# A change to a kernel

A Trainium2 kernel in raw Bass. Each change is traced through the code before it is run; then its result is given, and at the end why.

## The inputs

From the reference program:

~~~python
kernel_name = 'mk_conv_preact_d2_conv_nhwc256_r4_dc814e'
~~~

The reference program's inputs, by name, type and shape:

~~~text
x: float32 [32, 32, 32, 64]
L0_conv_q: float32 [2, 16]
L0_conv_Wk: float32 [64, 32]
L0_conv_Wv: float32 [64, 32]
L0_conv_Wmlp: float32 [32, 4]
L0_conv_alpha: float32 []
L0_conv_We: float32 [4, 3, 3, 64, 64]
L0_conv_be: float32 [4, 64]
L1_conv_t_in_w: float32 [256, 64]
L1_conv_t_conv_w: float32 [128, 4]
L1_conv_t_conv_b: float32 [128]
L1_conv_t_xproj_w: float32 [36, 128]
L1_conv_t_dt_w: float32 [128, 4]
L1_conv_t_dt_b: float32 [128]
L1_conv_t_A_log: float32 [128, 16]
L1_conv_t_D: float32 [128]
L1_conv_t_out_w: float32 [64, 128]
L1_conv_d_in_w: float32 [256, 64]
L1_conv_d_conv_w: float32 [128, 4]
L1_conv_d_conv_b: float32 [128]
L1_conv_d_xproj_w: float32 [36, 128]
L1_conv_d_dt_w: float32 [128, 4]
L1_conv_d_dt_b: float32 [128]
L1_conv_d_A_log: float32 [128, 16]
L1_conv_d_D: float32 [128]
L1_conv_d_out_w: float32 [64, 128]
~~~

## The kernel

This version passes the check below. Parts that the changes do not touch are left out, as marked.

~~~python
from contextlib import ExitStack
import concourse.bass as bass
from concourse import mybir
IMAGES, SIDE, CH = 32, 32, 64
HEADS, DIM_HEAD, EXPERTS, STEPS = 2, 16, 4, 3
PIX = SIDE * SIDE // 2
ROWS2 = SIDE // 2
INNER, STATES, TAPS = 128, 16, 4
SEQS = PIX // SIDE
UNITS = IMAGES * 4
MAIN, ANTI = 3 * 128, 3 * 64
PHASES = 2 * STEPS
PAD = TAPS - 1
WIDE = SIDE + PAD
def build(nc, x_in, wk, q, wvT, wmlp, alpha, we, be, mamba_w, out, mid_x, mid_n):
# ... lines 16 to 19 left out
    def sb(name, shape, dt=f32):
        return ctx.enter_context(nc.sbuf_tensor(name, shape, dt))
    def sem(name):
        return ctx.enter_context(nc.semaphore(name))
    with ctx:
# ... lines 25 to 83 left out
        with ExitStack() as setup_ctx:
# ... lines 85 to 111 left out
            def _(dve):
# ... lines 113 to 149 left out
                nc.vector.tensor_tensor(wk_sb[:], wk_sb[:], q_sb[:], ALU.mult).then_inc(dve_chain, 1)
# ... lines 151 to 153 left out
                for par in range(2):
                    rows = slice(64 * par, 64 * par + 64)
                    for n in range(HEADS):
                        at = 8 * par + 4 * n
# ... lines 158 to 165 left out
                for par in range(2):
                    rows = slice(64 * par, 64 * par + 64)
                    for n in range(HEADS):
                        at = 64 + 8 * par + 4 * n
# ... lines 170 to 205 left out
def stage1(nc, x_in, mid_x, norm_rows, c):
# ... lines 207 to 209 left out
    TEAM = 4
# ... lines 211 to 215 left out
    with ctx:
        def sb(name, shape, dt=f32):
            return ctx.enter_context(nc.sbuf_tensor(name, shape, dt))
        def sem(name):
            return ctx.enter_context(nc.semaphore(name))
        team, two = range(TEAM), range(2)
# ... lines 222 to 253 left out
        allowed = [sb(f"allowed_{g}", [128, TEAM, EXPERTS]) for g in two]
        penalty = [sb(f"penalty_{g}", [128, TEAM, EXPERTS]) for g in two]
        p_route = ctx.enter_context(nc.psum_tensor("p_route", [128, 512], f32))
        p_conv = [ctx.enter_context(nc.psum_tensor(f"p_conv{n}", [128, 512], f32)) for n in range(3)]
        p_modul = [ctx.enter_context(nc.psum_tensor(f"p_modul{b}", [128, 512], f32)) for b in two]
# ... lines 259 to 262 left out
        fresh_in = [sem(f"s1_fresh{g}") for g in two]
        x_loaded = [sem(f"s1_x_loaded{g}") for g in two]
        stored = [sem(f"s1_stored{g}") for g in two]
# ... lines 266 to 301 left out
        def ge(eng, s, value):
            if not isinstance(value, int) or value > 0:
                eng.wait_ge(s, value)
        def each_phase(eng, slot):
            for k in range(PHASES - 1):
                slot(0, k, False, True)
            with eng.Fori(0, BODIES - 1) as i:
                slot(i, PHASES - 1, True, True)
                for k in range(PHASES - 1):
                    slot(i + 1, k, True, True)
            slot(BODIES - 1, PHASES - 1, True, False)
        def norm_in_phase(i, k, before, after):
            if k == PHASES - 1:
                return (4 * i + 2, "in", 0) if after else None
            if k == 0:
                return (4 * i - 1 if before else 1, "in", 1)
            if k in (1, 2) and before:
                return (4 * i - 1 + k, "out", k - 1)
            return None
        def conv_taken(eng, i, k, a):
            if k < PHASES - 2:
                ge(eng, x_step, 16 * i + (4 * k + a + 1))
            else:
                ge(eng, x1_ready, 8 * i + (4 * (k - PHASES + 2) + a + 1))
        @block.sync
        def _(sp):
# ... lines 328 to 339 left out
            def turn(body):
                for g in two:
# ... lines 342 to 344 left out
            for g in two:
                fetch_fresh(0, g)
            sp.wait_ge(zeroed, ZEROS)
            for g in two:
                fetch(0, g)
            for g in two:
                sp.wait_ge(x_norm, g + 1)
                fetch_fresh(1, g)
            with sp.Fori(0, BODIES - 2) as i:
                for g in two:
# ... lines 355 to 358 left out
            for g in two:
                store(BODIES - 1, g)
            for g in two:
                sp.wait_ge(stored[g], 32 * TEAM * BODIES)
        @block.tensor
        def _(pe):
# ... lines 365 to 372 left out
            def score(i, k, a):
                g, t = k % 2, k // 2
                P = i * PHASES + k
                if a == 0:
                    ge(pe, parts_ready, P)
# ... lines 378 to 393 left out
            def modulation(P, a):
                pe.wait_ge(mod_w_ready, P + 1)
                ge(pe, padded_ready, 4 * P + a - 1)
                nc.tensor.matmul(p_modul[a % 2][:], mod_w[:, a, :], attn[:], start=True, stop=True).then_inc(modul_done, 1)
            def conv_main(i, k, a):
# ... lines 399 to 404 left out
                elif k:
                    conv_taken(pe, i, k - 1, a + 1)
                elif not isinstance(i, int) or i:
                    conv_taken(pe, i - 1, PHASES - 1, a + 1)
                for dx in range(3):
                    nc.tensor.matmul(bank[:], w_mixed[g][a][:, 0, dx, :], padded[g][a][:, :, dx:dx + SIDE],
                                     start=(dx == 0), stop=False)
            def conv_anti(i, k, a):
# ... lines 413 to 415 left out
                for dx in range(3):
                    mm = nc.tensor.matmul(bank[:], w_mixed[g][a][:, 1, dx, :], shifted[g][a][:, :, dx:dx + SIDE],
                                          start=False, stop=(dx == 2))
                mm.then_inc(conv_done, 1)
            def slot(i, k, before, after):
                norm = norm_in_phase(i, k, before, after)
                P = i * PHASES + k
                last = (i, k - 1) if k else (i - 1, PHASES - 1)
                runs_conv = k > 0 or before
                if runs_conv:
                    conv_main(*last, 0)
                score(i, k, TEAM - 1)
                swap(P)
                if norm:
                    group_mean(norm[0])
                if runs_conv:
                    conv_anti(*last, 0)
                total(P)
                if norm:
                    group_var(norm[0])
                if runs_conv:
                    conv_main(*last, 1)
                logits(P)
                modulation(P, 0)
                modulation(P, 1)
                if runs_conv:
                    conv_anti(*last, 1)
                    conv_main(*last, 2)
                modulation(P, 2)
                if runs_conv:
                    conv_anti(*last, 2)
                modulation(P, 3)
                if runs_conv:
                    conv_main(*last, 3)
                    conv_anti(*last, 3)
                if after:
                    for a in range(TEAM - 1):
                        score(*((i, k + 1) if k < PHASES - 1 else (i + 1, 0)), a)
# ... lines 454 to 459 left out
            each_phase(pe, slot)
# ... lines 461 to 468 left out
        def _(act):
# ... lines 470 to 479 left out
            def scale_experts(P, a):
                ge(act, w_ready, 4 * P + a - 1)
                b = a % 2
                nc.scalar.mul(mix0[b][:], c["we"][:, 0, :], wsel[:, a, 0:1]).then_inc(scaled, 1)
            def shift(P, g, a):
                ge(act, conv_done, 4 * (P - 2) + a + 1)
# ... lines 486 to 490 left out
            def slot(i, k, before, after):
                P, g = i * PHASES + k, k % 2
                norm = norm_in_phase(i, k, before, after)
                steps = 1 <= k <= PHASES - 2
                act.wait_ge(neg_top_ready, P + 1)
                ge(act, modul_done, 4 * P)
                nc.scalar.activation(attn[:], p_route[0:R, :], ACT.Exp, bias=neg_top[:],
                                     accum_out=parts[0:R, 1:2]).then_inc(exp_done, 1)
                if steps:
                    step_out(i, k - 1, 0)
                act.wait_ge(wexp_in, P + 1)
                nc.scalar.activation(prob[:], logit[:], ACT.Exp, scale=1.0 / 1.5).then_inc(wexp_done, 1)
                if norm:
                    group_root(norm[0])
                if steps:
                    step_out(i, k - 1, 1)
                act.wait_ge(wsel_ready, P + 1)
                scale_experts(P, 0)
                scale_experts(P, 1)
                if steps:
                    step_out(i, k - 1, 2)
                shift(P, g, 0)
                scale_experts(P, 2)
                shift(P, g, 1)
                if steps:
                    step_out(i, k - 1, 3)
                scale_experts(P, 3)
                shift(P, g, 2)
                shift(P, g, 3)
            group_root(0)
            act.wait_ge(zeroed, ZEROS)
            each_phase(act, slot)
# ... lines 523 to 525 left out
        def _(pool):
            for g in two:
                for a in team:
                    nc.gpsimd.memset(padded[g][a][:, :, 0:1], 0.0).then_inc(zeroed, 1)
                    nc.gpsimd.memset(padded[g][a][:, :, SIDE + 1:], 0.0).then_inc(zeroed, 1)
                    nc.gpsimd.memset(xn[g][a][:, :, 0:PAD], 0.0).then_inc(zeroed, 1)
        @block.vector
        def _(dve):
# ... lines 534 to 551 left out
            def norm_variance_in(n):
# ... lines 553 to 555 left out
                chain(nc.vector.tensor_tensor(gn[:, 2, :], gn[:, 1, :], gn[:, 1, :], ALU.mult))
# ... lines 557 to 560 left out
            def norm_apply(n, src, dst, finish):
                dve.wait_ge(gn_rs, n + 1)
                for src_r, dst_r in ((5, 8), (8, 9)):
                    chain(nc.vector.tensor_tensor(gn[:, 6, :], gn[:, src_r, :], gn[:, src_r, :], ALU.mult))
                    chain(nc.vector.tensor_tensor(gn[:, 6, :], gn[:, 6, :], gn[:, 3, :], ALU.mult))
                    chain(nc.vector.tensor_scalar(gn[:, 6, :], gn[:, 6, :], -0.5, 1.5, ALU.mult, ALU.add))
                    chain(nc.vector.tensor_tensor(gn[:, dst_r, :], gn[:, 6, :], gn[:, src_r, :], ALU.mult))
                for a in team:
                    to = dst[a][:] if finish is x_norm else dst[a][:, :, PAD:]
                    x = src[a][:] if finish is x_norm else src[a][:].rearrange("p (j w) -> p j w", w=SIDE)
                    o = nc.vector.tensor_scalar(to, x, gn[:, 0, a:a + 1], gn[:, 9, a:a + 1],
                                                ALU.subtract, ALU.mult)
# ... lines 573 to 587 left out
            def slot(i, k, before, after):
                g, t = k % 2, k // 2
                P = i * PHASES + k
                if k == PHASES - 1 and not isinstance(i, int):
# ... lines 592 to 594 left out
                elif k == PHASES - 1:
                    assert n_links[0] == LINKS, n_links[0]
                    n_links[0], n_links[1] = 0, (BODIES - 1) * LINKS + loop_start[0]
                norm = norm_in_phase(i, k, before, after)
# ... lines 599 to 605 left out
                elif k == 0 and before:
# ... lines 607 to 620 left out
                nc.vector.scalar_tensor_tensor(neg_top[:], top[0:R, :], -1.0, p_small[0:R, P_SWAP],
                                               ALU.mult, ALU.min).then_inc(neg_top_ready, 1)
                if 1 <= k <= 2 * (STEPS - 1):
                    chain(nc.vector.scalar_tensor_tensor(allowed[1 - g][:, :, 0:3], rank[:, :, 0:3], 0.5,
                                                         allowed[1 - g][:, :, 0:3], ALU.is_gt, ALU.mult))
                    chain(nc.vector.tensor_scalar(penalty[1 - g][:], allowed[1 - g][:], -1.0, 1e9, ALU.add, ALU.mult))
# ... lines 627 to 629 left out
                nc.vector.tensor_tensor_reduce(
                    out=scrap[:], in0=p_route[64:64 + R, :], in1=attn[:], scale=1.0, scalar=0.0,
                    op0=ALU.mult, op1=ALU.add, accum_out=parts[0:R, 0:1]).then_inc(parts_ready, 1)
                dve.wait_ge(sum_done, P + 1)
                chain(nc.vector.reciprocal(r[:], p_small[0:R, P_SUM][:, 1:2]))
                chain(nc.vector.tensor_tensor(ratio[:], p_small[0:R, P_SUM][:, 0:1], r[:], ALU.mult))
                nc.vector.tensor_scalar(ratios[:], c["pick"][:].rearrange("p a e -> p (a e)"), ratio[:], None, ALU.mult).then_inc(ratios_ready, 1)
                chain(nc.vector.tensor_scalar(kmap[:], r[:], float(PIX), c["gain"][0:R, 3:4], ALU.mult, ALU.mult))
                ge(dve, modul_done, 4 * P)
                nc.vector.tensor_scalar(mod_w[:].rearrange("p a c -> p (a c)"),
                                        c["spread"][:].rearrange("p a c -> p (a c)"), kmap[:], None,
                                        ALU.mult).then_inc(mod_w_ready, 1)
                if norm:
                    norm_variance(number)
                def modulate(a):
                    dve.wait_ge(modul_done, 4 * P + a + 1)
                    ge(dve, conv_done, 4 * (P - 2) + a + 1)
                    nc.vector.scalar_tensor_tensor(padded[g][a][:, :, 1:SIDE + 1],
                                                   p_modul[a % 2][:].rearrange("p (j w) -> p j w", j=ROWS2), 1.0,
                                                   xc[g][a][:].rearrange("p (j w) -> p j w", j=ROWS2),
                                                   ALU.add, ALU.mult).then_inc(padded_ready, 1)
                dve.wait_ge(logit_done, P + 1)
                chain(nc.vector.tensor_tensor(logit[:], p_small[:, P_LOGIT].rearrange("p (a e) -> p a e", e=EXPERTS),
                                              allowed[g][:], ALU.mult))
                chain(nc.vector.tensor_tensor(logit[:], logit[:], penalty[g][:], ALU.add))
                chain(nc.vector.reduce_max(col[:, 0, :], logit[:], X))
                def per_image(j):
                    return col[:, j, :].unsqueeze(2).broadcast_to([128, TEAM, EXPERTS])
# ... lines 658 to 662 left out
                chain(nc.vector.tensor_tensor(prob[:], prob[:], per_image(2), ALU.mult))
                w_e = prob[:].unsqueeze(3).broadcast_to([128, TEAM, EXPERTS, EXPERTS])
                w_j = prob[:].unsqueeze(2).broadcast_to([128, TEAM, EXPERTS, EXPERTS])
                nc.vector.tensor_tensor(above[:], w_j, w_e, ALU.is_gt)
                chain(nc.vector.tensor_tensor(equal[:], w_j, w_e, ALU.is_equal))
                chain(nc.vector.tensor_tensor(equal[:], equal[:],
                                              c["tie"][:].unsqueeze(1).broadcast_to([128, TEAM, EXPERTS, EXPERTS]), ALU.mult))
                chain(nc.vector.tensor_tensor(above[:], above[:], equal[:], ALU.add))
                chain(nc.vector.reduce_sum(rank[:], above[:], X))
                chain(nc.vector.scalar_tensor_tensor(chosen[:], rank[:], 1.5, prob[:], ALU.is_lt, ALU.mult))
# ... lines 673 to 675 left out
                ge(dve, w_ready, 4 * P)
                nc.vector.tensor_tensor(wsel[:], chosen[:], per_image(5), ALU.mult).then_inc(wsel_ready, 1)
                modulate(1)
                dve.wait_ge(wsel_ready, P + 1)
                chain(nc.vector.tensor_tensor(bias_e[:], wsel[:],
                                              c["be"][:].unsqueeze(1).broadcast_to([128, TEAM, EXPERTS]), ALU.mult))
# ... lines 682 to 684 left out
                def mix_first(a):
                    dve.wait_ge(scaled, 4 * P + a + 1)
                    nc.vector.scalar_tensor_tensor(mix0[a % 2][:], c["we"][:, 1, :], wsel[:, a, 1:2], mix0[a % 2][:],
                                                   ALU.mult, ALU.add).then_inc(mix_ready, 1)
                def mix_second(a):
                    dve.wait_ge(mix_ready, 8 * P + (1, 2, 5, 6)[a])
                    nc.vector.scalar_tensor_tensor(mix0[a % 2][:], c["we"][:, 2, :], wsel[:, a, 2:3], mix0[a % 2][:],
                                                   ALU.mult, ALU.add).then_inc(mix_ready, 1)
                def mix_last(a):
                    dve.wait_ge(mix_ready, 8 * P + (3, 4, 7, 8)[a])
                    ge(dve, conv_done, 4 * (P - 2) + a + 1)
                    nc.vector.scalar_tensor_tensor(w_mixed[g][a][:].rearrange("p m d c -> p (m d c)"), c["we"][:, 3, :],
                                                   wsel[:, a, 3:4], mix0[a % 2][:], ALU.mult, ALU.add).then_inc(w_ready, 1)
# ... lines 698 to 716 left out
            for g in two:
# ... lines 718 to 722 left out
            each_phase(dve, slot)
# ... lines 724 to 728 left out
def stage2(nc, mid_x, norm_rows, out, c):
    f32, bf16 = mybir.dt.float32, mybir.dt.bfloat16
    ACT, ALU = mybir.ActivationFunctionType, mybir.AluOpType
    ident, wi_rows, wi_cols, w_rows, w_cols, d_diag, wcb, wbc, wdt, wdtb, wa, wo = (
        c[k] for k in ("ident", "wi_rows", "wi_cols", "w_rows", "w_cols", "d_diag", "wcb", "wbc", "wdt", "wdtb", "wa", "wo"))
    N = STATES
    HALF = SIDE // 2
    ROWS, COLS = 0, 1
    BODIES = IMAGES - 2
    TURN = 5
    DEEP = 8
    LAG = 5
    AHEAD = 4
    CHUNK = 2
# ... lines 743 to 754 stand in the diff
            return ctx.enter_context(nc.sbuf_tensor(name, shape, dt))
        def ps(name):
            return ctx.enter_context(nc.psum_tensor(name, [128, 512], f32))
        def sem(name):
            return ctx.enter_context(nc.semaphore(name))
        norm_in = [sb(f"norm_in{h}", [128, SEQS * WIDE]) for h in range(2)]
        resid = sb("resid", [128, PIX])
        rows_out = sb("rows_out", [128, SIDE, ROWS2])
        cols_in = sb("cols_in", [128, SIDE, ROWS2 + 2])
        result = sb("result", [128, ROWS2, SIDE])
        two, four = range(2), range(4)
        gate = [sb(f"gate{n}", [128, PIX]) for n in four]
        xconv = [sb(f"xconv{b}", [128, PIX]) for b in two]
        soft = sb("soft", [128, PIX])
# ... lines 769 to 775 stand in the diff
        bc_scratch = [nc.dram_tensor(f"bc_scratch{b}", (STATES, 2, PIX), f32, kind="Internal").ap() for b in two]
        pool_drive = [sb(f"pool_drive{b}", [128, 2, PIX]) for b in two]
        read = sb("read", [128, DEEP, PIX])
        gated = [sb(f"gated{b}", [128, PIX]) for b in two]
        p_a, p_b = ps("p_a"), ps("p_b")
        p_dtx = ps("p_dtx")
        p_drive = ctx.enter_context(nc.psum_tensor("p_drive", [128, 4, 512], f32))
        p_y = ps("p_y")
        norm_loaded = [sem(f"norm_loaded{h}") for h in two]
        resid_loaded = sem("resid_loaded")
        out_stored = sem("out_stored")
        conv_done = sem("conv_done")
# ... lines 788 to 800 left out
        bc_loaded = [sem(f"bc_loaded{k}") for k in range(CHUNKS)]
# ... lines 802 to 804 left out
        drive_moved = sem("drive_moved")
        decay_done = sem("decay_done")
        drive_done = sem("drive_done")
        scan_done = sem("scan_done")
        read_done = sem("read_done")
# ... lines 810 to 813 left out
        cols_ready = sem("cols_ready")
        decay_zeroed = sem("decay_zeroed")
        def ge(eng, s, value):
            if not isinstance(value, int) or value > 0:
                eng.wait_ge(s, value)
        def gate_of(unit):
            m, half, image = unit
            if m == ROWS:
                return half + 2 * image if isinstance(image, int) and image < 2 else half + 2
            return half + 2 * (image - IMAGES + 2) if isinstance(image, int) and image >= IMAGES - 2 else half
        def each_unit(eng, slot):
            first = [(ROWS, v % 2, v // 2) for v in range(4)]
# ... lines 826 to 842 stand in the diff
            def spread_bc(i, unit, b):
                def at(per, more):
                    return per * unit + more if i is None else 4 * per * i + (per * unit + more)
                sp.wait_ge(rows_copied, at(1, 1))
                for j in two:
                    if j:
                        ge(sp, read_done, at(PAIRS, 1 - PAIRS))
                    sp.dma_start(bc_scratch[b][:, j, :], bc_rows[b][STATES * j:STATES * j + STATES, :]).then_inc(rows_stored, 16)
                sp.wait_ge(rows_stored, at(32, 32))
                for k in range(CHUNKS):
                    if k:
                        ge(sp, read_done, at(PAIRS, k + 1 - PAIRS))
                    part = bc_scratch[b][CHUNK * k:CHUNK * k + CHUNK].rearrange("s j n -> (s j n)")
                    sp.dma_start(bc_all[:, CHUNK * k:CHUNK * k + CHUNK, :, :].rearrange("p s j n -> p (s j n)"),
                                 part.partition_broadcast(128)).then_inc(bc_loaded[k], 16)
            def fetch_norm(image, before):
                for h in two:
                    ge(sp, z_done, before + h)
# ... lines 861 to 863 left out
            def store(image):
                sp.wait_ge(left, 4 * image + 6 if not isinstance(image, int) or image < IMAGES - 1 else UNITS)
# ... lines 866 to 886 left out
            for n in range(BODIES - 1, IMAGES):
                for v in range(4 if n == BODIES - 1 else 3):
                    if n < IMAGES - 1:
                        spread_bc(None, 4 * n + 5 + v, (v + 1) % 2)
                    if v == 2:
                        store(n)
                        if n < IMAGES - 1:
                            fetch_resid(n + 1)
            sp.wait_ge(out_stored, 16 * IMAGES)
        @block.tensor
        def _(pe):
            def rows_of(half):
                return norm_in[half][:].rearrange("p (q t) -> p q t", t=WIDE)
            def project_conv(u, unit):
                m, half, image = unit
                if m == ROWS:
                    pe.wait_ge(norm_loaded[half], 32 * image + 32)
                else:
                    pe.wait_ge(cols_ready, image + 1)
                ge(pe, left, u - 2)
                ge(pe, rows_copied, u)
                if m == ROWS:
                    for pair in two:
                        mm = nc.tensor.matmul(p_a[:], w_rows[:, pair, :],
                                              rows_of(half)[:, :, PAD - 2 * pair:PAD - 2 * pair + SIDE],
                                              start=(pair == 0), stop=(pair == 1))
                else:
                    for p, terms in ((0, ((0, 0), (1, 1), (2, 2))), (1, ((3, 0), (4, 1)))):
                        for n, shift in terms:
                            mm = nc.tensor.matmul(p_a[:, 256 * p:256 * p + 256], w_cols[:, n, :],
                                                  cols_in[:, HALF * half:HALF * half + HALF, 2 - shift:2 - shift + ROWS2],
                                                  start=(shift == 0), stop=((n, shift) == terms[-1]))
                mm.then_inc(conv_done, 1)
            def project_z(u, unit):
                m, half, _ = unit
                ge(pe, dt_ready, u)
                if m == ROWS:
                    nc.tensor.matmul(p_b[:], wi_rows[0:CH, INNER:], rows_of(half)[0:CH, :, PAD:],
                                     start=True, stop=True).then_inc(z_done, 1)
                else:
                    for p in two:
                        mm = nc.tensor.matmul(p_b[:, 256 * p:256 * p + 256], wi_cols[p][:, INNER:],
                                              cols_in[:, HALF * half:HALF * half + HALF, 2:], start=True, stop=True)
                    mm.then_inc(z_done, 1)
            def project_bc(u, b, unit):
                m = unit[0]
                pe.wait_ge(xconv_ready, u + 1)
                nc.tensor.matmul(p_a[0:2 * N, :], wbc[m][:], xconv[b][:],
                                 start=True, stop=True).then_inc(bc_done, 1)
            def project_dt(u, b, unit):
                m = unit[0]
                pe.wait_ge(xconv_ready, u + 1)
                pe.wait_ge(gate_ready, u + 1)
                nc.tensor.matmul(p_b[:], wdt[m][:], xconv[b][:], start=True, stop=True).then_inc(dtraw_done, 1)
            def sum_dt(u):
                pe.wait_ge(relu_done, u + 1)
                nc.tensor.matmul(p_b[:], ident[:], relu[:], start=True, stop=False)
                pe.wait_ge(soft_steps, 3 * u + 3)
                nc.tensor.matmul(p_b[:], ident[:], soft[:], start=False, stop=True).then_inc(dt_summed, 1)
            def add_skip(u, b, unit):
                ge(pe, gated_done, u)
                nc.tensor.matmul(p_y[:], d_diag[unit[0]][:], xconv[b][:], start=True, stop=False).then_inc(skip_added, 1)
            def add_state(u, b, s):
                pe.wait_ge(read_done, PAIRS * u + s // 2 + 1)
                nc.tensor.matmul(p_y[:], ident[:], read[:, s % DEEP, :], start=False, stop=(s == N - 1)).then_inc(y_added, 1)
            def project_out(u, b, unit, rows_used):
                m, half, _ = unit
                pe.wait_ge(rows_copied, rows_used)
                pe.wait_ge(gated_done, u + 1)
                if m == ROWS:
                    mm = nc.tensor.matmul(p_a[CH * half:CH * half + CH, :], wo[0][:], gated[b][:],
                                          start=True, stop=True)
                else:
                    pe.wait_ge(resid_loaded, 16 * unit[2] + 16)
                    nc.tensor.matmul(p_a[:, 0:256], ident[:],
                                     resid[:].rearrange("p (j w) -> p w j", w=SIDE)[:, HALF * half:HALF * half + HALF, :],
                                     start=True, stop=False)
                    by_parity = gated[b][:].rearrange("p (n r) -> p n r", r=2)
                    for p in two:
# ... lines 966 to 972 stand in the diff
                    if s >= LAG:
                        add_state(u, b, s - LAG)
                    elif before:
# ... lines 976 to 997 stand in the diff
            project_out(UNITS - 1, 1, (COLS, 1, IMAGES - 1), UNITS)
        @block.scalar
        def _(act):
            def in_order(bank, m):
                if m == ROWS:
                    return bank[:].rearrange("p (q t) -> p q t", t=SIDE)
                return bank[:].rearrange("p (r w j) -> p w j r", r=2, w=HALF)
            def same_shape(ap, m):
                if m == ROWS:
                    return ap.rearrange("p (q t) -> p q t", t=SIDE)
                return ap.rearrange("p (w j r) -> p w j r", w=HALF, r=2)
            def silus(u, b, unit):
                m = unit[0]
                act.wait_ge(conv_done, u + 1)
                ge(act, skip_added, u - 1)
                ge(act, dtx_ready, u - 1)
                nc.scalar.activation(same_shape(xconv[b][:], m), in_order(p_a, m), ACT.Silu,
                                     bias=wcb[m][:]).then_inc(xconv_ready, 1)
                act.wait_ge(z_done, u + 1)
                ge(act, gated_done, u - 3)
                nc.scalar.activation(same_shape(gate[gate_of(unit)][:], m), in_order(p_b, m), ACT.Silu).then_inc(gate_ready, 1)
            def exp_ln_tables():
                nc.scalar.preload_act_table_set("natural_log_exp_and_others")
            def copy_rows(u, b):
                ge(act, rows_stored, 32 * (u - 1))
                act.wait_ge(bc_done, u + 1)
                nc.scalar.copy(bc_rows[b][:], p_a[0:2 * STATES, :]).then_inc(rows_copied, 1)
            def copy_dt(u, b):
                act.wait_ge(dt_summed, u + 1)
                ge(act, decay_done, N * (u - 1))
                nc.scalar.copy(dt[b][:].rearrange("p q t -> p (q t)"), p_b[:]).then_inc(dt_ready, 1)
            def copy_dtx(u, b):
                act.wait_ge(dtx_ready, u + 1)
                ge(act, drive_done, len(BY_DVE) * u)
                nc.scalar.copy(p_dtx[:], dtx[b][:]).then_inc(dtx_copied, 1)
            def soft_step(u, m, k):
                if k == 0:
                    act.wait_ge(dtraw_done, u + 1)
                    ge(act, dt_summed, u)
                    nc.scalar.activation(soft[:], p_b[:], ACT.Abs, bias=wdtb[m][:]).then_inc(soft_steps, 1)
                    nc.scalar.activation(relu[:], p_b[:], ACT.Relu, bias=wdtb[m][:]).then_inc(relu_done, 1)
                elif k == 1:
                    act.wait_ge(soft_steps, 3 * u + 1)
                    nc.scalar.activation(soft[:], soft[:], ACT.Exp, scale=-1.0).then_inc(soft_steps, 1)
                else:
                    act.wait_ge(soft_steps, 3 * u + 2)
                    nc.scalar.activation(soft[:], soft[:], ACT.Ln, bias=1.0).then_inc(soft_steps, 1)
            def leave_rows(u, b, unit):
                _, half, image = unit
                rows = slice(CH * half, CH * half + CH)
                act.wait_ge(proj_done, u + 1)
                ge(act, cols_ready, image)
                nc.scalar.copy(rows_out[rows, :, :].rearrange("p w j -> p j w"),
                               p_a[rows, :].rearrange("p (j w) -> p j w", w=SIDE)).then_inc(left, 1)
            def leave_cols(u, unit):
                _, half, image = unit
                act.wait_ge(proj_done, u + 1)
                ge(act, out_stored, 16 * image)
                cols = slice(HALF * half, HALF * half + HALF)
                nc.scalar.copy(result[:, :, cols].rearrange("p j w -> p w j"),
                               p_a[:, 0:256].rearrange("p (w j) -> p w j", w=HALF)).then_inc(left, 1)
            def hold_rows(rows_unit, cols_unit):
                act.wait_ge(left, rows_unit + 1)
                if cols_unit is not None:
                    act.wait_ge(z_done, cols_unit + 1)
                nc.scalar.copy(cols_in[:, :, 2:], rows_out[:]).then_inc(cols_ready, 1)
# ... lines 1064 to 1078 stand in the diff
                    elif after:
                        decay(u + 1, 1 - b, after[0], s + AHEAD - N)
                    if s + MOVE_LEAD in BY_POOL:
# ... lines 1082 to 1118 stand in the diff
            leave_cols(UNITS - 1, (COLS, 1, IMAGES - 1))
        @block.gpsimd
        def _(pool):
# ... lines 1122 to 1128 stand in the diff
                pool.wait_ge(dt_ready, u + 1)
                ge(pool, dtx_copied, u - 1)
                nc.gpsimd.tensor_tensor(dtx[b][:], dt[b][:].rearrange("p q t -> p (q t)"), xconv[b][:],
                                        ALU.mult).then_inc(dtx_ready, 1)
            def make_drive(u, b, s):
                n = BY_POOL.index(s)
                pool.wait_ge(bc_loaded[s // CHUNK], 16 * u + 16)
                if n == 0:
                    pool.wait_ge(dtx_ready, u + 1)
# ... lines 1138 to 1144 stand in the diff
                    elif s + POOL_LEAD - N in BY_POOL and after:
                        make_drive(u + 1, 1 - b, s + POOL_LEAD - N)
                    if s % 2:
                        read_states(u, b, s - 1)
# ... lines 1149 to 1197 stand in the diff
    import numpy as np
    import concourse.bacc as bacc
    from concourse import mybir as mb
    from concourse.bass_utils import run_bass_kernel_spmd as run
    f32 = mb.dt.float32
    nc = bacc.Bacc("TRN2", target_bir_lowering=False, num_devices=1)
    arrays = {}
    def give(name, a):
        a = np.ascontiguousarray(a)
        arrays[name] = a
        return nc.dram_tensor(name, a.shape, f32, kind="ExternalInput").ap()
    def both(a):
        return np.concatenate([a, a], axis=0)
# ... lines 1211 to 1247 left out
~~~

## The check

Each version is built for the chip and then run in the instruction-level simulator with its race detector on. The run must end, and the outputs must be finite and agree with the reference within bounds. A version can fail by a data race, a semaphore race, a deadlock, NaN or inf, wrong values, a read of memory that it has not written, or a refusal by the build. The simulator fills memory that was never written with NaN and refuses most reads of bytes that still belong to an earlier tile.

## Change 1, to the kernel above

~~~diff
--- before.py
+++ after.py
@@ -743,12 +743,12 @@
     CHUNKS = N // CHUNK
     PAIRS = N // 2
     BY_POOL = (0, 8)
-    BY_DVE = tuple(s for s in range(N) if s - s % 2 not in BY_POOL)
-    POOL_LEAD = 4
+    BY_DVE = tuple(p for p in range(PAIRS) if 2 * p not in BY_POOL)
+    POOL_LEAD = 6
     MOVE_LEAD = 2
-    AT = dict(gated=5, project_out=8, leave=10, hold_rows=1,
-              project_in=0, project_z=1, silus=2, project_bc=3, project_dt=3, copy_rows=4, soft=4,
-              sum_dt=7, copy_dt=8, dtx=9, copy_dtx=14)
+    AT = dict(project_out=7, leave=8, hold_rows=1,
+              project_in=9, project_z=10, silus=11, project_bc=12, project_dt=12, copy_rows=13, soft=13,
+              sum_dt=0, copy_dt=1, dtx=5, copy_dtx=15)
     ctx = ExitStack()
     with ctx:
         def sb(name, shape, dt=f32):
@@ -769,7 +769,7 @@
         relu = sb("relu", [128, PIX])
         dt = [sb(f"dt{b}", [128, SEQS, SIDE]) for b in two]
         dtx = [sb(f"dtx{b}", [128, PIX]) for b in two]
-        decays = [sb(f"decays{b}", [128, PIX]) for b in range(DEEP)]
+        decays = sb("decays", [128, DEEP, PIX])
         state = sb("state", [128, DEEP, PIX])
         bc_rows = [sb(f"bc_rows{b}", [2 * STATES, PIX]) for b in two]
         bc_all = sb("bc_all", [128, STATES, 2, PIX])
@@ -826,17 +826,18 @@
             last = [(COLS, v % 2, IMAGES - 2 + v // 2) for v in range(4)]
             def around(i):
                 return [(ROWS, 1, i + 1), (COLS, 0, i), (COLS, 1, i), (ROWS, 0, i + 2), (ROWS, 1, i + 2),
-                        (COLS, 0, i + 1)]
+                        (COLS, 0, i + 1), (COLS, 1, i + 1)]
+            opening = first + [(COLS, 0, 0), (COLS, 1, 0)]
             for v in range(4):
-                slot(v, v % 2, first[v - 1] if v else None, first[v], (first + [(COLS, 0, 0)])[v + 1])
+                slot(v, v % 2, opening[v - 1] if v else None, *opening[v:v + 3])
             with eng.Fori(0, BODIES // TURN) as i:
                 for r in range(TURN):
                     units = around(TURN * i + r)
                     for v in range(4):
-                        slot(4 * TURN * i + (4 + 4 * r + v), v % 2, units[v], units[v + 1], units[v + 2])
+                        slot(4 * TURN * i + (4 + 4 * r + v), v % 2, *units[v:v + 4])
             for v in range(4):
-                slot(UNITS - 4 + v, v % 2, last[v - 1] if v else (ROWS, 1, IMAGES - 1), last[v],
-                     last[v + 1] if v < 3 else None)
+                slot(UNITS - 4 + v, v % 2, last[v - 1] if v else (ROWS, 1, IMAGES - 1),
+                     *(last + [None, None])[v:v + 3])
         block = ctx.enter_context(nc.Block())
         @block.sync
         def _(sp):
@@ -966,7 +967,7 @@
                         mm = nc.tensor.matmul(p_a[CH * p:CH * p + CH, 0:256], wo[1][:], by_parity[:, :, p],
                                               start=False, stop=True)
                 mm.then_inc(proj_done, 1)
-            def slot(u, b, before, unit, after):
+            def slot(u, b, before, unit, after, later):
                 for s in range(N):
                     if s == LAG:
                         add_skip(u, b, unit)
@@ -976,22 +977,24 @@
                         add_state(u - 1, 1 - b, N - LAG + s)
                     if s == AT["project_out"] and before:
                         project_out(u - 1, 1 - b, before, u + 2 if after else UNITS)
-                    if s == AT["project_in"] and after:
-                        project_conv(u + 1, after)
-                    if s == AT["project_z"] and after:
-                        project_z(u + 1, after)
-                    if s == AT["project_bc"] and after:
-                        project_bc(u + 1, 1 - b, after)
-                    if s == AT["project_dt"] and after:
-                        project_dt(u + 1, 1 - b, after)
+                    if s == AT["project_in"] and later:
+                        project_conv(u + 2, later)
+                    if s == AT["project_z"] and later:
+                        project_z(u + 2, later)
+                    if s == AT["project_bc"] and later:
+                        project_bc(u + 2, b, later)
+                    if s == AT["project_dt"] and later:
+                        project_dt(u + 2, b, later)
                     if s == AT["sum_dt"] and after:
                         sum_dt(u + 1)
             pe.wait_ge(padded, 3)
-            project_conv(0, (ROWS, 0, 0))
-            project_z(0, (ROWS, 0, 0))
-            project_bc(0, 0, (ROWS, 0, 0))
-            project_dt(0, 0, (ROWS, 0, 0))
-            sum_dt(0)
+            for h in two:
+                project_conv(h, (ROWS, h, 0))
+                project_z(h, (ROWS, h, 0))
+                project_bc(h, h, (ROWS, h, 0))
+                project_dt(h, h, (ROWS, h, 0))
+                if h == 0:
+                    sum_dt(0)
             each_unit(pe, slot)
             for s in range(N - LAG, N):
                 add_state(UNITS - 1, 1, s)
@@ -1064,15 +1067,15 @@
             def decay(u, b, m, s):
                 if s == 0:
                     act.wait_ge(dt_ready, u + 1)
-                ge(act, scan_done, N * u + s + 1 - DEEP)
-                nc.scalar.activation(decays[s % DEEP][:].rearrange("p (q t) -> p q t", t=SIDE)[:, :, 1:],
+                ge(act, scan_done, PAIRS * u + s // 2 + 1 - DEEP // 2)
+                nc.scalar.activation(decays[:, s % DEEP, :].rearrange("p (q t) -> p q t", t=SIDE)[:, :, 1:],
                                      dt[b][:, :, 1:], ACT.Exp, scale=wa[m][:, s:s + 1]).then_inc(decay_done, 1)
             def move_drive(u, s):
                 n = BY_POOL.index(s)
                 act.wait_ge(pool_drive_done, len(BY_POOL) * u + n + 1)
-                ge(act, scan_done, N * u + s - 2)
+                ge(act, scan_done, PAIRS * u + s // 2 - 1)
                 nc.scalar.copy(p_drive[:, s % 4:s % 4 + 2, :], pool_drive[n][:]).then_inc(drive_moved, 1)
-            def slot(u, b, before, unit, after):
+            def slot(u, b, before, unit, after, later):
                 for s in range(N):
                     if s + AHEAD < N:
                         decay(u, b, unit[0], s + AHEAD)
@@ -1082,37 +1085,37 @@
                         move_drive(u, s + MOVE_LEAD)
                     elif s + MOVE_LEAD - N in BY_POOL and after:
                         move_drive(u + 1, s + MOVE_LEAD - N)
-                    if s == AT["hold_rows"] and unit[:2] == (COLS, 1) and not (isinstance(u, int) and u == UNITS - 1):
+                    if s == AT["hold_rows"] and unit[:2] == (COLS, 1) and not (isinstance(u, int) and u >= UNITS - 3):
                         hold_rows(u - 2, u)
-                    if s == AT["hold_rows"] and isinstance(u, int) and u == 3:
-                        hold_rows(1, None)
+                    if s == AT["leave"] + 1 and isinstance(u, int) and u in (2, UNITS - 4):
+                        hold_rows(u - 1, None if u == 2 else u + 1)
                     if s == AT["leave"] and before:
                         if before[0] == ROWS:
                             leave_rows(u - 1, 1 - b, before)
                         else:
                             leave_cols(u - 1, before)
-                    if s == AT["silus"] and after:
-                        silus(u + 1, 1 - b, after)
+                    if s == AT["silus"] and later:
+                        silus(u + 2, b, later)
                         exp_ln_tables()
-                    if s == AT["copy_rows"] and after:
-                        copy_rows(u + 1, 1 - b)
-                    if AT["soft"] <= s < AT["soft"] + 3 and after:
-                        soft_step(u + 1, after[0], s - AT["soft"])
+                    if s == AT["copy_rows"] and later:
+                        copy_rows(u + 2, b)
+                    if AT["soft"] <= s < AT["soft"] + 3 and later:
+                        soft_step(u + 2, later[0], s - AT["soft"])
                     if s == AT["copy_dt"] and after:
                         copy_dt(u + 1, 1 - b)
                     if s == AT["copy_dtx"] and after:
                         copy_dtx(u + 1, 1 - b)
             act.wait_ge(decay_zeroed, DEEP)
-            silus(0, 0, (ROWS, 0, 0))
-            exp_ln_tables()
-            copy_rows(0, 0)
-            for k in range(3):
-                soft_step(0, ROWS, k)
-            copy_dt(0, 0)
-            copy_dtx(0, 0)
-            for s in BY_POOL:
-                if s < MOVE_LEAD:
-                    move_drive(0, s)
+            for h in two:
+                silus(h, h, (ROWS, h, 0))
+                exp_ln_tables()
+                copy_rows(h, h)
+                for k in range(3):
+                    soft_step(h, ROWS, k)
+                if h == 0:
+                    copy_dt(0, 0)
+                    copy_dtx(0, 0)
+            move_drive(0, 0)
             for s in range(AHEAD):
                 decay(0, 0, ROWS, s)
             each_unit(act, slot)
@@ -1122,7 +1125,7 @@
             def read_states(u, b, s):
                 pool.wait_ge(bc_loaded[s // CHUNK], 16 * u + 16)
                 ge(pool, y_added, N * u + s + 2 - DEEP)
-                pool.wait_ge(scan_done, N * u + s + 2)
+                pool.wait_ge(scan_done, PAIRS * u + s // 2 + 1)
                 nc.gpsimd.tensor_tensor(read[:, s % DEEP:s % DEEP + 2, :], state[:, s % DEEP:s % DEEP + 2, :],
                                         bc_all[:, s:s + 2, 1, :], ALU.mult).then_inc(read_done, 1)
             def make_dtx(u, b):
@@ -1138,7 +1141,7 @@
                 ge(pool, drive_moved, len(BY_POOL) * (u - 1) + n + 1)
                 nc.gpsimd.tensor_tensor(pool_drive[n][:], dtx[b][:].unsqueeze(1).broadcast_to([128, 2, PIX]),
                                         bc_all[:, s:s + 2, 0, :], ALU.mult).then_inc(pool_drive_done, 1)
-            def slot(u, b, before, unit, after):
+            def slot(u, b, before, unit, after, later):
                 for s in range(N):
                     if s + POOL_LEAD in BY_POOL:
                         make_drive(u, b, s + POOL_LEAD)
@@ -1149,49 +1152,51 @@
                     if s == AT["dtx"] and after:
                         make_dtx(u + 1, 1 - b)
             make_dtx(0, 0)
-            for s in BY_POOL:
-                if s < POOL_LEAD:
-                    make_drive(0, 0, s)
+            make_drive(0, 0, 0)
             each_unit(pool, slot)
         @block.vector
         def _(dve):
-            def make_drive(u, b, s):
-                if s not in BY_DVE:
-                    return
-                if s == BY_DVE[0]:
+            def make_drives(u, p):
+                if p == BY_DVE[0]:
                     dve.wait_ge(dtx_copied, u + 1)
-                dve.wait_ge(bc_loaded[s // CHUNK], 16 * u + 16)
-                ge(dve, scan_done, N * u + s - 3)
-                nc.vector.tensor_tensor(p_drive[:, s % 4, :], bc_all[:, s, 0, :], p_dtx[:], ALU.mult).then_inc(drive_done, 1)
-            def scan(u, s):
-                dve.wait_ge(decay_done, N * u + s + 1)
-                if s not in BY_DVE:
-                    dve.wait_ge(drive_moved, len(BY_POOL) * u + BY_POOL.index(s - s % 2) + 1)
+                dve.wait_ge(bc_loaded[p], 16 * u + 16)
+                ge(dve, scan_done, PAIRS * u + p - 1)
+                nc.vector.tensor_tensor(p_drive[:, 2 * (p % 2):2 * (p % 2) + 2, :], bc_all[:, 2 * p:2 * p + 2, 0, :],
+                                        p_dtx[:].unsqueeze(1).broadcast_to([128, 2, PIX]), ALU.mult).then_inc(drive_done, 1)
+            def scan_pair(u, p):
+                dve.wait_ge(decay_done, N * u + 2 * p + 2)
+                if p in BY_DVE:
+                    dve.wait_ge(drive_done, len(BY_DVE) * u + BY_DVE.index(p) + 1)
                 else:
-                    dve.wait_ge(drive_done, len(BY_DVE) * u + BY_DVE.index(s) + 1)
-                ge(dve, read_done, PAIRS * u + s // 2 + 1 - DEEP // 2)
-                nc.vector.tensor_tensor_scan(state[:, s % DEEP, :], decays[s % DEEP][:], p_drive[:, s % 4, :], 0.0,
+                    dve.wait_ge(drive_moved, len(BY_POOL) * u + BY_POOL.index(2 * p) + 1)
+                ge(dve, read_done, PAIRS * u + p + 1 - DEEP // 2)
+                at = 2 * p % DEEP
+                nc.vector.tensor_tensor_scan(state[:, at:at + 2, :].rearrange("p s n -> p (s n)"),
+                                             decays[:, at:at + 2, :].rearrange("p s n -> p (s n)"),
+                                             p_drive[:, 2 * (p % 2):2 * (p % 2) + 2, :].rearrange("p s n -> p (s n)"), 0.0,
                                              ALU.mult, ALU.add).then_inc(scan_done, 1)
             def apply_gate(u, b, unit):
                 dve.wait_ge(y_added, N * u + N)
                 dve.wait_ge(gate_ready, u + 1)
                 ge(dve, proj_done, u - 1)
                 nc.vector.tensor_tensor(gated[b][:], gate[gate_of(unit)][:], p_y[:], ALU.mult).then_inc(gated_done, 1)
-            def slot(u, b, before, unit, after):
-                for s in range(N):
-                    if s + 1 < N:
-                        make_drive(u, b, s + 1)
-                    elif after:
-                        make_drive(u + 1, 1 - b, 0)
-                    scan(u, s)
-                    if s == AT["gated"] and before:
+            def slot(u, b, before, unit, after, later):
+                for half in two:
+                    p = 4 * half
+                    scan_pair(u, p)
+                    make_drives(u, p + 1)
+                    make_drives(u, p + 2)
+                    scan_pair(u, p + 1)
+                    if half == 0 and before:
                         apply_gate(u - 1, 1 - b, before)
+                    scan_pair(u, p + 2)
+                    make_drives(u, p + 3)
+                    scan_pair(u, p + 3)
             for h in two:
                 nc.vector.memset(norm_in[h][:], 0.0).then_inc(padded, 1)
             nc.vector.memset(cols_in[:], 0.0).then_inc(padded, 1)
             for s in range(DEEP):
-                nc.vector.memset(decays[s][:], 0.0).then_inc(decay_zeroed, 1)
-            make_drive(0, 0, 0)
+                nc.vector.memset(decays[:, s, :], 0.0).then_inc(decay_zeroed, 1)
             each_unit(dve, slot)
             apply_gate(UNITS - 1, 1, (COLS, 1, IMAGES - 1))
 def kernel(**inputs):
~~~

### Trace

1. The hunks, in order.
- Constants: `BY_DVE` now lists pairs; 2p not in (0, 8) gives p = 1, 2, 3, 5, 6, 7. `POOL_LEAD` is 6, and `AT` is rearranged.
- `decays` becomes one [128, 8, 512] tensor of the same total size.
- `each_unit` passes a fourth unit, `later`.
- PE: projections run for u+2, and the prologue covers units 0 and 1 (p_a, p_b).
- ACT: `scan_done` counts pairs; `hold_rows` moves; `silus`, `copy_rows` and `soft_step` run for u+2.
- Pool: the `scan_done` wait in `read_states` counts pairs, and `make_drive(0, 0, 0)` is direct.
- DVE: `make_drives` and `scan_pair` handle two states, over two PSUM banks each.

2. Unit lists. `opening[v:v+3]` at v=3 gives units 3, 4, 5. `around` has 7 entries, so v=3 takes 3..6. In the tail, slot 124 gets 124, 125, 126; slot 125 has later 127; slot 126 has later None; slot 127 has after and later None. The last loop trip names (COLS, 1, 30) for unit 125, which agrees with `last[1]`.

3. p_a. Slot u has project_out(u-1) at 7, leave(u-1) at 8 and conv(u+2) at 9. Conv waits `left` ≥ u, which is leave(u-1), and `rows_copied` ≥ u+2, set in slot u-1. project_out(u-1) waits `rows_copied` ≥ u+2, so bc(u+1) has left the bank. At u=127 this is UNITS.
Can project_out(126) overtake leave(125) when no conv lies between? It waits `gated_done` ≥ 127, which needs every scan of unit 126. Those need decays that ACT issues after the leave at s=8 of slot 126, and the Trainium skill's PSUM page states that ScalarE's queue is strict FIFO. The final project_out(127) has the same chain.

4. p_b. z(u+2) at s=10 waits `dt_ready` ≥ u+2, from copy_dt(u+1) at ACT s=1. dt(u+2) waits `gate_ready` ≥ u+3. sum_dt(u+2), in slot u+1 at s=0, waits `relu_done` ≥ u+3, and the relu follows the Abs that also reads the bank. The `soft` and `relu` rewrite for u+2 waits `dt_summed` ≥ u+2, which is sum_dt(u+1).
In the prologue, z(1) waits `dt_ready` ≥ 1: PE's `sum_dt(0)` precedes h=1, and ACT's `copy_dt(0, 0)` lies in h=0. copy_dtx(0) needs only Pool's make_dtx(0). The prologue moves on.

5. Buffers with two copies. silus(u+2) overwrites xconv[b] after `skip_added` ≥ u+1 (add_skip(u), PE s=5) and `dtx_ready` ≥ u+1. ACT reaches it at s=11, and PE's s=12 waits come after, so there is no cycle. Gates repeat every 4 units: unit u+2 reuses that of u-2, and the wait becomes `gated_done` ≥ u-1, exactly apply_gate(u-2). copy_rows(u+2) waits `rows_stored` ≥ 32(u+1), the store of unit u. copy_dt(u+1) waits `decay_done` ≥ 16u, all decays of u-1.

6. cols_in has one copy; do image counts still fit? At u=2, s=9, hold_rows(1, None) follows leave(1) at s=8 and gives `cols_ready` 1; conv(4) in slot 2, s=9 needs 1. At u=5, hold_rows(3, 5) waits `left` ≥ 4 and `z_done` ≥ 6, giving 2; conv(8) in slot 6 needs 2. Loop holds at u = 5, 9, ..., 121 make 30, total 31. Slot 124 calls hold_rows(123, 125): `left` ≥ 124 is its own leave at s=8, and `z_done` ≥ 126 comes from slot 123. It gives 32, which conv(126) at s=9 needs. `u >= UNITS - 3` drops 125 and 127. leave_rows of image 2 starts in slot 7 and needs `cols_ready` 2, set in slot 5.

7. Scan arithmetic. The flattened scan runs 1024 elements. Does state leak from s into s+1? Element 512 is t=0 of the second row; decays write only `[:, :, 1:]`, and the memset zeroes the rest, so the state restarts there. The full middle slices flatten contiguously. The scan has one PSUM input, p_drive, beside decays; make_drives also has one, p_dtx, with a step-0 broadcast. The skill's page of advanced engine details allows one instruction to read several PSUM banks; the matmul bank limit concerns TensorE only. Outputs are fp32.

8. Pair counters. Pair p is complete at `scan_done` 8u+p+1.
- Decay s waits 8u + s//2 - 3: pair s//2 - 4, the slot's previous user.
- scan_pair waits `decay_done` 16u+2p+2 and `read_done` 8u+p-3, reads of pair p-4.
- make_drives waits 8u+p-1, pair p-2, which used the same banks.
- move_drive s=0 waits 8u-1, pair 6 of u-1; s=8 waits 8u+3, pair 2. Both use banks 0 and 1, and DVE's drives 7 and 3 use banks 2 and 3 meanwhile.
- `drive_done` totals 6 per unit, matching copy_dtx's `len(BY_DVE) * u`.
- read_states waits 8u + s//2 + 1, its own pair.

9. DVE order. Per half it is scan p, drives p+1 and p+2, scan p+1, scan p+2, drive p+3, scan p+3. Drive 2 needs scan 0; drive 3 needs scan 1; drive 6 needs scan 4. All come earlier. Pair 0 and pair 4 come through Pool and ACT: move 8 at ACT s=6 needs pair 2, and its Pool drive is issued at s=2; move 0 of u+1 at s=14 follows the Pool drive at s=10.
apply_gate(u-1) after scan 1 waits `y_added` ≥ 16u. PE adds those by s=4 of slot u, after sum_dt(u+1), whose soft steps ended in slot u-1. ACT in that slot needs pair 6 of u-1 and drive 7, both issued before apply_gate. No cycle.

10. PE stalled at conv, s=9, has added states 0..4 of u. Reads up to pair 5 can go on (pair 5 needs 4 adds). ACT reaches s=8 with pair 2 done and `proj_done` u from PE s=7. Thus conv is released without reads beyond that.

11. SP keeps its order. Can conv starting earlier lock with it? spread_bc(w)'s last chunk waits for all reads of w-1, so a fetch_norm standing behind spread_bc(1) would block conv(2) in slot 0. The lines that place fetch_norm (866 to 886) are left out, so this cannot be decided. Its printed wait is on `z_done`, which now comes earlier. In the printed tail, store(29) stands between spread_bc(123) and spread_bc(124) and waits leave(121), from slot 122; Pool first needs unit 124's rows in slot 123, s=10. That part is free.

12. Weighing. No printed line shows a fault. The riskiest access is the rewrite of the single cols_in for image 31 while PE projects two units ahead; `hold_rows(u - 1, None if u == 2 else u + 1)` with its `z_done` wait closes it. The remaining risk is a deadlock through the unprinted place of fetch_norm. The forecast is a pass.

Verdict before the run: it passes the check (chance of passing: 80 in 100).

### Result

The version passed the check. It also gave the right result on a Trainium2 chip.

## Why change 1 passed

A near version deadlocked:

~~~text
DeadlockException: Deadlock detected!
simulate(): machine quiescent with 5 timeline(s) still parked — deadlock:
  Core 0: ACT waits for PE, PE waits for ACT.
  The program has branches, so an instruction said to be still to come may never run.
  Core 0: ACT is stuck at I-9463 (EventSemaphore, just before kernel.py:1017): conv_done (Sem154) is 126 and must be >= 127. PE I-6824 (Matmult, kernel.py:917) would add 1, but comes 5 instructions after I-6819, where PE is stuck; 1 more instruction would add to it.
[cut]
~~~

From that version to this one:

~~~diff
--- before.py
+++ after.py
@@ -1086,8 +1086,8 @@
                     elif s + MOVE_LEAD - N in BY_POOL and after:
                         move_drive(u + 1, s + MOVE_LEAD - N)
-                    if s == AT["hold_rows"] and unit[:2] == (COLS, 1) and not (isinstance(u, int) and u == UNITS - 1):
+                    if s == AT["hold_rows"] and unit[:2] == (COLS, 1) and not (isinstance(u, int) and u >= UNITS - 3):
                         hold_rows(u - 2, u)
-                    if s == AT["leave"] + 1 and isinstance(u, int) and u == 2:
-                        hold_rows(1, None)
+                    if s == AT["leave"] + 1 and isinstance(u, int) and u in (2, UNITS - 4):
+                        hold_rows(u - 1, None if u == 2 else u + 1)
                     if s == AT["leave"] and before:
                         if before[0] == ROWS:
~~~

Running projections two units ahead could most easily break at the end, where `last` puts two COLS images back to back.

Conv(126) reads image 31 from `cols_in`. PE issues it in slot 124 at s=9, behind `pe.wait_ge(cols_ready, image + 1)`, that is 32. ACT is in-order, and in slot 124 at s=11 it reaches `silus(126)`, which waits `conv_done` ≥ 127. The copy that brings `cols_ready` to 32 must therefore come earlier on ACT.

`if s == AT["leave"] + 1 and isinstance(u, int) and u in (2, UNITS - 4):` puts `hold_rows(123, 125)` at s=9 of slot 124, just after leave(123) at s=8. `u >= UNITS - 3` drops the later call.

The near version excluded only `u == UNITS - 1`. Its 32nd `cols_ready` came from slot 125, s=1, behind the `silus(126)` wait. The message shows this: ACT stuck with `conv_done` 126 and needing 127, and PE stuck 5 instructions before the Matmult that would add it. A COLS conv has five matmuls and the last one adds to `conv_done`, so an instruction five earlier stands just before the first, at the conv's waits. The message does not name PE's semaphore, but the copies that bring `left` to 124 and `rows_copied` to 126 come on ACT before s=11 of slot 124, which leaves `cols_ready`. The deciding rule is in the code: ACT must not wait for a conv before issuing the copy that conv needs.

The trace in hindsight. The forecast was right. Step 6 decided it: 1 + 30 + 1 copies give `cols_ready` 32, and "It gives 32, which conv(126) at s=9 needs" puts the last copy in slot 124, ahead of the s=11 `silus` wait. 

Step 12 named the right access, but stressed the `z_done` wait, which guards the overwrite of image 30; the copy's place in slot 124 is what averts the near version's deadlock.

Step 11 rested on left-out lines for `fetch_norm`. The result settles that doubt: no deadlock arises there in the simulator, and the chip run gave the right result.

To carry over. When a software pipeline is made to run one unit further ahead, recompute by hand the slot of each single-buffer refill in the peeled first and last units. Check that the refilling engine issues it before its own wait for the consumer.
